# A change to a kernel

A Trainium2 kernel in raw Bass. Each change is traced through the code before it is run; then its result is given, and at the end why.

## The inputs

From the reference program:

~~~python
kernel_name = 'mk_gnn_preln_d4_gnn_r16_f4b2e1'
~~~

The reference program's inputs, by name, type and shape:

~~~text
x: float32 [6250, 128]
src: int32 [200000]
dst: int32 [200000]
edge_attr_16: float32 [200000, 16]
edge_type_8: int32 [200000]
L0_gnn_W_l: float32 [128, 128]
L0_gnn_b_l: float32 [128]
L0_gnn_W_r: float32 [128, 128]
L1_gnn_coeff: float32 [8, 2]
L1_gnn_W: float32 [3, 128, 128]
L1_gnn_h_bias: float32 [128]
L1_gnn_loop_weight: float32 [128, 128]
L2_gnn_Wq: float32 [128, 128]
L2_gnn_bq: float32 [128]
L2_gnn_Wk: float32 [128, 128]
L2_gnn_bk: float32 [128]
L2_gnn_Wv: float32 [128, 128]
L2_gnn_bv: float32 [128]
L2_gnn_We: float32 [16, 128]
L2_gnn_Wskip: float32 [128, 128]
L2_gnn_bskip: float32 [128]
L2_gnn_Wbeta: float32 [384, 1]
~~~

## The kernel

This version passes the check below. Parts that the changes do not touch are left out, as marked.

~~~python
import concourse.bass as bass
from concourse import mybir
from concourse.alu_op_type import AluOpType as ALU
from contextlib import ExitStack
F32 = mybir.dt.float32
I32 = mybir.dt.int32
U16 = mybir.dt.uint16
BF16 = mybir.dt.bfloat16
F16 = mybir.dt.float16
ACT = mybir.ActivationFunctionType
AX = mybir.AxisListType
ENGINE = mybir.EngineType
P = 128
N, D, E = 6250, 128, 200000
NB = -(-N // P)
# ... lines 16 to 18 left out
EP, EC = P, 1564
EH = EP // 2
# ... lines 21 to 29 stand in the diff
QW = D + QE + HEADS
CQ = EC // 4
K = 16
GC = 4
DEALS = EC // GC
GB = 4
RING = 4
# ... lines 37 to 39 left out
CHUNKS = SPANS * CT
NOWHERE = DEALS * P
LIFT = 1 << 14
LOW = 64
BINS = 64
ATTR = 17
LB = 7
# ... lines 47 to 52 stand in the diff
EVERY = P // LOADS
FIRST = 6
LISTED = (TILES // 4 - 2 - FIRST) // EVERY
# ... lines 56 to 59 left out
        self.eng, self.sem, self.n = eng, sem, 0
    def link(self, ins):
        ins.then_inc(self.sem, 1)
        self.n += 1
        self.eng.wait_ge(self.sem, self.n)
def wide(stat, rows=NB):
# ... lines 66 to 71 left out
        last = nc.vector.bn_stats(moments[:, b, :], src[:, b, :])
# ... lines 73 to 85 left out
        last = nc.vector.tensor_scalar(tmp[:, b, :], src[:, b, :], stat[:, 0, b:b + 1], stat[:, 1, b:b + 1], ALU.subtract, ALU.mult)
# ... lines 87 to 105 left out
def blocks_of(nc, engine, table, first, count, below=NB):
# ... lines 107 to 110 left out
def build(nc, x_in, src_in, dst_in, ea_in, et_in, wl_in, bl_in, wr_in, coeff_in, w1_in, hb_in, loop_in,
          wq_in, bq_in, wk_in, bk_in, wv_in, bv_in, we_in, wskip_in, bskip_in, wbeta_in, out):
    h_tab = nc.dram_tensor("h_tab", (NB * P, D), F32).ap()
    kv_tab = nc.dram_tensor("kv_tab", (NB * P, 2 * D), F32).ap()
    dealt_dst = nc.dram_tensor("dealt_dst", (TRASH * K + TILES * P, WD), BF16).ap()
    staged = nc.dram_tensor("staged", (NOWHERE + P, K * WS), I32).ap()
    by_src = nc.dram_tensor("by_src", (TILES * P, WS), I32).ap()
    by_dst = dealt_dst[TRASH * K:, :]
    listed_dst = nc.dram_tensor("listed_dst", (LISTED, P), I32).ap()
    with ExitStack() as keep:
# ... lines 121 to 126 stand in the diff
        def ranks_of(name, where):
            return (sb(f"chunk_{name}", [P, EC], F32, where), sb(f"slot_{name}", [P, EC], F32, where),
# ... lines 129 to 131 left out
        tmp = sb("tmp", [P, NB, D])
        stat = sb("stat", [P, 4, NB])
        moments = sb("moments", [P, NB, 6])
        ident = sb("ident", [P, P])
        place = sb("place", [P, P])
        minus = sb("minus", [P, P])
        before = sb("before", [P, P], F16)
        blk_dst = sb("blk_dst", [1, TILES], I32)
        blk_src = sb("blk_src", [1, TILES], I32)
# ... lines 141 to 145 left out
        eps = sb("eps", [P, 1])
        trash = sb("trash", [P, RING])
        with ExitStack() as edges:
            ranks_src = ranks_of("src", edges)
            words_src = sb("words_src", [P, EC, 2], F32, edges)
            chunk_row = sb("chunk_row", [P, CHUNKS], I32, edges)
            with ExitStack() as others:
# ... lines 153 to 158 left out
                done_with = rank_phase(nc, x_in, src_in, dst_in, et_in, x, h, tmp, moments, stat, ident, place, minus, before, lane, blk_dst, blk_src,
                                       ends_src, eps, trash, ranks_dst, ranks_src, words_dst, words_src, h_tab, by_dst, staged, first_done,
                                       shift, ends, rises, owner, chunk_no)
                done_with = deal_phase(nc, ranks_dst, shift, words_dst, place, trash, dealt_dst, sent_dst, done_with,
                                       ends, rises, owner, chunk_no, chunk_row)
            with ExitStack() as sums0:
                acc = sb("acc0", [P, NB, D + 1], F32, sums0)
# ... lines 166 to 172 stand in the diff
            of = Weights(nc, sums1)
            flat = tmp[:].rearrange("p b d -> p (b d)")
            scan = [flat[:, n * TILES:(n + 1) * TILES].unsqueeze(2) for n in range(3)]
            relation_phase(nc, acc, x, scan, place, minus, lane, ident, blk_dst, blk_src, by_dst, by_src, listed_dst, h_tab, done_with, coeff_in, of,
                           (w1_in, hb_in, loop_in, wq_in, bq_in, wk_in, bk_in, wv_in, bv_in, we_in, wskip_in, bskip_in, wbeta_in))
            with ExitStack() as heads:
                qtab = sb("qtab", [P, NB, QW], F32, heads)
                skip = tmp
                part = sb("guard_score", [P, 2, NB, HEADS], F32, heads)
                zs = sb("zs", [P, NB], F32, heads)
                project_phase(nc, acc, x, h, tmp, moments, stat, ident, eps, of, scan + [ends_src], code, kv_tab, qtab, skip, zs,
                              by_src, rep_row, rep, part, guard_rows)
                att = acc[:].rearrange("p b c -> p (b c)")[:, 0:NB * (D + HEADS)].rearrange(
# ... lines 186 to 192 stand in the diff
               shift, ends, rises, owner, chunk_no):
    with ExitStack() as own:
        sb = lambda name, shape, dt=F32: own.enter_context(nc.sbuf_tensor(name, list(shape), dt))
        done_with = []
        def sem(name):
            done_with.append(own.enter_context(nc.semaphore(name)))
            return done_with[-1]
# ... lines 200 to 204 left out
        onehot = [sb(f"onehot{s}", [P, EC], F16)[:] for s in range(2)]
        onehot += [after_zero[:, t * EC // 2:(t + 1) * EC // 2].bitcast(F16) for t in range(BINS_AHEAD - 2)]
        room = tmp[:].rearrange("p b d -> p (b d)")
# ... lines 208 to 226 left out
        tile_no = sb("tile_no", [BINS, TILES], F16)
# ... lines 228 to 242 left out
        oh_ready = [sem(f"onehot_ready{s}") for s in range(2)]
# ... lines 244 to 256 left out
        with nc.Block() as block:
# ... lines 258 to 459 left out
            def _(pe):
                pe.wait_ge(consts, 1)
                for turn in range(2):
# ... lines 463 to 508 left out
                        last = nc.tensor.matmul(banks[1][:, c, 0:CQ], last_lift[:], row_eq[:, cut], start=False, stop=True)
# ... lines 510 to 516 stand in the diff
class Fetcher:
    def __init__(self, nc, own, engine, tag, table, width, begin, lists=None, edges=None, room=None):
        self.nc, self.engine, self.table, self.begin, self.width = nc, engine, table, begin, width
        self.lists, self.edges = lists, edges
        if room is None:
            self.listed = [own.enter_context(nc.sbuf_tensor(f"{tag}_listed{n}", [1, P], I32))[:] for n in range(2)]
# ... lines 523 to 526 left out
        self.listed_ready, self.rows_ready = ([own.enter_context(nc.semaphore(f"{tag}_{name}_ready{n}")) for n in range(2)] for name in ("listed", "fetched"))
        self.semaphores = self.listed_ready + self.rows_ready
        self.count = (TILES // 4 - 2 - begin) // EVERY
# ... lines 530 to 534 left out
    def load_list(self, eng, n):
# ... lines 536 to 539 left out
        eng.dma_start(self.listed[n % 2], self.edges[t * P:(t + 1) * P, 0:1].rearrange("r w -> w r"),
                      allow_slow_non_contiguous=True).then_inc(self.listed_ready[n % 2], 16)
    def step(self, eng, q, freed):
        if q < self.begin or q - self.begin >= self.count * EVERY:
            return
        n, first = (q - self.begin) // EVERY, (q - self.begin) % EVERY * LOADS
        if q == self.begin:
            self.load_list(eng, 0)
        if first == 0:
# ... lines 549 to 551 left out
            if n + 1 < self.count:
                self.load_list(eng, n + 1)
        _, rows = self.nc.values_load_multi_w_load_instructions(
            self.listed[n % 2][0:1, first:first + LOADS], engines=(self.engine,), min_val=0, max_val=NB * P - 1,
            skip_runtime_bounds_check_because="the sort writes row numbers below NB * P")
        for r in range(LOADS):
# ... lines 558 to 564 stand in the diff
    with ExitStack() as own:
        sb = lambda name, shape, dt=F32: own.enter_context(nc.sbuf_tensor(f"{tag}_{name}", list(shape), dt))
        sem = lambda name: own.enter_context(nc.semaphore(f"{tag}_{name}"))
        words = [sb(f"words{b}", [P, T16, 3], I32) for b in range(3)]
# ... lines 569 to 584 stand in the diff
                blocks = tiles_of(sorted_edges, T16)
# ... lines 586 to 604 stand in the diff
                        pool.wait_ge(summed, pairs_of(q - RING))
                    k, at = q // Q16, q % Q16 * H
# ... lines 607 to 613 stand in the diff
            @block.vector
            def _(dve):
                def one_hots(q):
                    k, at = q // Q16, q % Q16 * H
                    if q >= RING:
# ... lines 619 to 632 stand in the diff
                    for j in range(H):
                        if j % 2 == 0:
                            dve.wait_ge(summed, pairs_of(q - 1) + j // 2 + 1)
                        if q * H + j > 0:
                            dve.wait_ge(added, q * H + j)
                        a = acc[:, bass.ds(blocks[j], 1), :]
                        nc.vector.tensor_tensor(a, a, sums[q % SUMS][:, j:j + 1, 0:P], ALU.add).then_inc(added, 1)
            @block.tensor
# ... lines 641 to 655 stand in the diff
                        done = nc.tensor.matmul(sums[q % SUMS][:, j, 0:P], of[j], onehot[b][:, j, :],
                                                start=True, stop=True)
                        if j % 2 == 1:
                            done.then_inc(summed, 1)
class Dealer:
    def __init__(self, nc, own, tag, ranks, carried, dt, span, place, table, sent, room=None):
        self.nc, self.carried, self.dt, self.span, self.place, self.table = nc, carried, dt, span, place, table
        self.chunk, self.slot, self.first, self.opened = ranks
        self.ints = 0 if dt == BF16 else 1
        sb = lambda name, shape, dt=F32: own.enter_context(nc.sbuf_tensor(f"{tag}_{name}", list(shape), dt))
        self.semaphores = []
        def sem(name):
            self.semaphores.append(own.enter_context(nc.semaphore(f"{tag}_{name}")))
            return self.semaphores[-1]
# ... lines 670 to 691 left out
        self.moves, table = ps("moves"), ps("table")
        self.places, self.iota = table, table[:, GB * GC * K:GB * GC * K + P]
        self.in_slot = table[:, 0:GB * GC * K].rearrange("p (c k) -> p c k", k=K)
        self.parted, self.framed, self.spread, self.laid = sem("parted"), sem("framed"), sem("spread"), sem("laid")
# ... lines 696 to 705 left out
        iota = self.iota[0:BINS, :].unsqueeze(1).to_broadcast([BINS, n, P])
        of = lambda table, at: table[:, at:at + n].unsqueeze(2).to_broadcast([BINS, n, P])
# ... lines 708 to 721 left out
        at = lo % GB * GC
        in_slot = self.in_slot[:, at:at + n, :]
        to = self.filled[b][:, 0:n, :].rearrange("p c (k w) -> p c k w", k=K)
        for first, last, of in words:
# ... lines 726 to 739 left out
        k, m, at = g // GB % 2, g // self.span % 2, g % self.span * GC
# ... lines 741 to 784 left out
        pair, count = g // 2 % (RING // 2), min(2, DEALS - g)
# ... lines 786 to 798 left out
        self.table = table.rearrange("(r k) w -> r (k w)", k=K)
# ... lines 800 to 804 left out
        self.onehot = [sb16(f"onehot_of{b}", [P, GB, P, GC]) for b in range(2)]
# ... lines 806 to 808 left out
        self.numbered = own.enter_context(nc.semaphore(f"{tag}_numbered"))
        self.semaphores.append(self.numbered)
        words = self.places[:, GB * GC * K:GB * GC * K + P * GC // 2]
        self.words_of_numbers, self.iota16 = words, words.bitcast(BF16).rearrange("p (j c) -> p j c", c=GC)
        self.iota = self.iota16[:, 0:K, 0]
# ... lines 814 to 818 left out
        for to, of, n in ((self.chunk16, self.chunk, EC), (self.first16, self.first, DEALS + 1), (self.opened16, self.opened, DEALS)):
# ... lines 820 to 833 left out
        iota = self.iota16[0:BINS, :, :]
        of = lambda table, at: table[:, at:at + GB].unsqueeze(1).to_broadcast([BINS, P, GB])
# ... lines 836 to 868 left out
        pool.indirect_dma_start(self.table, bass.IndirectOffsetOnAxis(ap=self.rows[:, r:r + 1], axis=0),
                                self.out[r].rearrange("p k w -> p (k w)"), None).then_inc(self.sent[r], 16)
# ... lines 871 to 874 left out
        self.nc, self.ends, self.rises, self.owner, self.chunk_no, self.chunk_row = nc, ends, rises, owner, chunk_no, chunk_row
        sb = lambda name, shape: own.enter_context(nc.sbuf_tensor(f"chunks_{name}", list(shape), F32))
        sem = lambda name: own.enter_context(nc.semaphore(f"chunks_{name}"))
# ... lines 878 to 885 left out
        own = self.owner[:, m * P:m * P + n]
# ... lines 887 to 953 left out
def sum_deal_phase(nc, acc, place, blk, sorted_edges, listed, table, ranks, words_src, ea_in, room, staged, sent, rows_ready, done_with,
                   x, bias, w_raw, wl_in, bl_in, wr_in):
    H, AHEAD, cols, WORDS = G // 2, 2, D + 1, 4
    QUADS = TILES // H
    BATCH = ATTR * GC
    with ExitStack() as own:
        sb = lambda name, shape, dt=F32: own.enter_context(nc.sbuf_tensor(f"l0_{name}", list(shape), dt))
        done_here = []
        def sem(name):
            done_here.append(own.enter_context(nc.semaphore(f"l0_{name}")))
            return done_here[-1]
# ... lines 965 to 967 left out
        words = [sb(f"words{b}", [P, T16, WD], BF16) for b in range(WORDS)]
        index = [sb(f"index{b}", [P, T16, 1], I32) for b in range(WORDS)]
        rows = [sb(f"rows{b}", [P, H, cols]) for b in range(RING)]
        onehot = [sb(f"onehot{b}", [P, H, P]) for b in range(RING)]
        sums = [own.enter_context(nc.psum_tensor(f"l0_sums{b}", [P, H, GAP], F32)) for b in range(2)]
        words_ready = [sem(f"words_ready{b}") for b in range(WORDS)]
        indexed, oh_ready, summed, added, cleared = sem("indexed"), sem("onehot_ready"), sem("pair_summed"), sem("added"), sem("cleared")
        w_loaded = sem("w_loaded")
        pairs_of = lambda q: 2 * (q + 1)
# ... lines 977 to 979 left out
        taken = lambda q: 0 if by_sp.number_at(q) is None else 1
        far_words, far_index = sb("far_words", [P, LISTED, 2], BF16), sb("far_index", [P, LISTED, 1], I32)
        far_loaded, far_indexed, far_stored = sem("far_loaded"), sem("far_indexed"), sem("far_stored")
        Q16 = T16 // H
        with nc.Block() as block:
            @block.sync
            def _(sp):
                blocks = tiles_of(sorted_edges, T16)
# ... lines 988 to 994 left out
                        sp.dma_start(attr[k % 2][part, 0:hi - lo, :], of[:, lo:hi, :]).then_inc(attr_ready[k % 2], 16)
# ... lines 996 to 1002 stand in the diff
                sp.dma_start(far_words[:], sorted_edges.rearrange("(t p) w -> p t w", p=P)[:, far:TILES:4 * EVERY, 0:2]).then_inc(far_loaded, 16)
                attributes(0)
                sp.wait_ge(far_indexed, 1)
                sp.dma_start(listed.rearrange("n p -> p n"), far_index[:].rearrange("p n a -> p (n a)"), allow_slow_non_contiguous=True).then_inc(far_stored, 16)
                for q in range(QUADS):
# ... lines 1008 to 1014 stand in the diff
                    if q % 2 == 1 and q - 1 < DEALS:
                        deal.store(sp, q - 1)
                    if q == 12:
                        sp.dma_start(w_raw[:, 0, :], wl_in).then_inc(w_loaded, 16)
                        sp.dma_start(w_raw[:, 1, :], wr_in).then_inc(w_loaded, 16)
# ... lines 1020 to 1023 left out
            def _(pool):
                for sem in done_with:
                    pool.sem_clear(sem)
                for q in range(QUADS):
                    b = q % RING
                    if q >= RING:
                        pool.wait_ge(summed, pairs_of(q - RING))
                    if q % Q16 == 0:
                        pool.wait_ge(indexed, q // Q16 + 1)
# ... lines 1033 to 1095 left out
            def _(pe):
                pe.wait_ge(cleared, 1)
                gathered = [0] * RING
                for q in range(QUADS):
# ... lines 1100 to 1102 left out
                    pe.wait_ge(oh_ready, q + 1)
                    gathered[b] += H - taken(q)
                    pe.wait_ge(rows_ready[b], 16 * gathered[b])
# ... lines 1106 to 1109 left out
                    for j in range(H):
                        if j % 2 == 0 and q >= 2:
                            pe.wait_ge(added, (q - 2) * H + j + 2)
                        done = nc.tensor.matmul(sums[q % 2][:, j, 0:cols], onehot[b][:, j, :], of[j],
                                                start=True, stop=True)
# ... lines 1115 to 1121 stand in the diff
        def sem(name):
            done_here.append(own.enter_context(nc.semaphore(f"l0n_{name}")))
            return done_here[-1]
        ps = lambda name: own.enter_context(nc.psum_tensor(f"l0n_{name}", [P, LB + 1, P], F32))
# ... lines 1126 to 1130 left out
        taken, turned, copied, product, summed = sem("taken"), sem("turned"), sem("copied"), sem("product"), sem("summed")
        var_ready, root_ready, centred, h_ready, h_stored = sem("var"), sem("root"), sem("centred"), sem("h_ready"), sem("h_stored")
        R = NB // LB
# ... lines 1134 to 1140 stand in the diff
            def _(sp):
                rows = h_tab.rearrange("(r b p) d -> r p b d", b=LB, p=P)
                lists = by_src.rearrange("(t s k) w -> s t (k w)", s=CT, k=K)
                for k in range(CHUNKS):
                    sp.wait_ge(fetch_ready[k % FETCH], 16 * (k // FETCH + 1))
                    m, n = k // CT, span_tiles(k // CT)
                    sp.dma_start(lists[k % CT, m * P:m * P + n], fetched[k % FETCH][0:n]).then_inc(fetch_stored[k % FETCH], 16)
# ... lines 1148 to 1155 left out
                for n in range(FETCH):
                    sp.wait_ge(fetch_stored[n], 16 * (-(-(CHUNKS - n) // FETCH)))
# ... lines 1158 to 1235 left out
class Weights:
    QS, ZS = D + QE + 1 + D, D + QE
    LOADS = 16
    def __init__(self, nc, own):
        self.nc = nc
        sb = lambda name, shape: own.enter_context(nc.sbuf_tensor(f"w_{name}", list(shape), F32))
        sem = lambda name: own.enter_context(nc.semaphore(f"w_{name}"))
# ... lines 1243 to 1250 left out
        sb = lambda name, shape: own.enter_context(self.nc.sbuf_tensor(f"w_{name}", list(shape), F32))
# ... lines 1252 to 1307 left out
def relation_phase(nc, acc, x, scan, place, minus, lane, ident, blk_dst, blk_src, by_dst, by_src, listed_dst, h_tab, done_with, coeff_in, of, weights_in):
    H, AHEAD, WORDS = G // 2, 2, 4
    QUADS, T4 = TILES // H, RING * H
    with ExitStack() as own:
        sb = lambda name, shape, dt=F32: own.enter_context(nc.sbuf_tensor(f"l1_{name}", list(shape), dt))
        sem = lambda name: own.enter_context(nc.semaphore(f"l1_{name}"))
        words = [sb(f"words{b}", [P, T16, WD], BF16) for b in range(WORDS)]
        places = [sb(f"places{b}", [P, T16, 2], I32) for b in range(WORDS)]
# ... lines 1316 to 1320 left out
        onehot = [sb(f"onehot{b}", [P, H, P], BF16) for b in range(RING)]
        weighted = [sb(f"weighted{b}", [P, H, BASES, P]) for b in range(RING)]
        onehot_s = [sb(f"onehot_s{b}", [P, H, P], BF16) for b in range(RING)]
        tile_no = sb("tile_no", [P, TILES, 1])
        power = sb("power", [P, T4, 2], I32)
        mark, found = sb("mark", [P, T4, 1]), sb("found", [P, T4, 1])
        cont, codes = scan[0], scan[1]
        numbers = scan[2].rearrange("p t a -> p (t a)")
        ones = sb("ones", [1, P])
        blk_f = codes.rearrange("p t a -> p (t a)")[0:1, :]
        sums = [own.enter_context(nc.psum_tensor(f"l1_sums{s}", [P, H, GAP], F32)) for s in range(2)]
        pick = own.enter_context(nc.psum_tensor("l1_pick", [P, T4, 32], F32))
        table = own.enter_context(nc.psum_tensor("l1_table", [P, 512], F32))
        iota, iota_s = table[:, 0:P], table[:, P:2 * P]
        coeff_of = table[:, 2 * P:2 * P + RELS * BASES].rearrange("p (r b) -> p b r", b=BASES)
        laid = sem("laid")
        ps_w = own.enter_context(nc.psum_tensor("l1_weights", [P, 512], F32))
        of.scratch(own)
        dready = [sem(f"words_ready{b}") for b in range(WORDS)]
        sready = [sem(f"places_ready{b}") for b in range(WORDS)]
        indexed, weighing, weighed, coeff_loaded = sem("indexed"), sem("weighing"), sem("weighed"), sem("coeff_loaded")
        rows_ready = [sem(f"rows_ready{b}") for b in range(RING)]
        scaled, summed, added, cleared = sem("scaled"), sem("pair_summed"), sem("added"), sem("cleared")
        oh_ready, ohs_ready, picked = sem("onehot_ready"), sem("onehot_s_ready"), sem("picked")
        decoded, links, kept, steps, numbered = sem("decoded"), sem("links"), sem("kept"), sem("steps"), sem("numbered")
        blk_ready, spread_out, read_out = sem("blk_ready"), sem("blocks_spread"), sem("read_out")
        spread = [sums[c // 2][:].rearrange("p (b j) w -> p b (j w)", b=2)[:, c % 2, 0:TILES // 4] for c in range(4)]
        pairs_of = lambda q: 2 * (q + 1)
        freed = lambda q: (summed, pairs_of(q))
        by_sp = Fetcher(nc, own, ENGINE.SP, "l1_sp", h_tab, D, FIRST, lists=listed_dst)
        taken = lambda q: 0 if by_sp.number_at(q) is None else 1
        Q16 = T16 // H
        with nc.Block() as block:
            @block.sync
            def _(sp):
# ... lines 1356 to 1374 stand in the diff
                nc.gpsimd.iota(tile_no[:].rearrange("p t a -> p (t a)"), pattern=[[CODE, TILES]], base=0, channel_multiplier=0,
                               allow_small_or_imprecise_dtypes=True).then_inc(numbered, 1)
                for q in range(QUADS):
                    b = q % RING
                    if q >= RING:
                        pool.wait_ge(summed, pairs_of(q - RING))
                    if q % Q16 == 0:
                        pool.wait_ge(indexed, q // Q16 + 1)
                    pool.nop(nofuse=True)
                    for j in range(H - taken(q)):
                        pool.indirect_dma_start(rows[b][:, j, :], None, h_tab,
                                                bass.IndirectOffsetOnAxis(ap=index[q // Q16 % WORDS][:, q % Q16 * H + j, :], axis=0)).then_inc(rows_ready[b], 16)
                for sem in done_with:
                    pool.sem_clear(sem)
            @block.scalar
            def _(act):
                for q in range(QUADS):
                    b = q % RING
                    if q >= RING:
                        act.wait_ge(summed, pairs_of(q - RING))
# ... lines 1395 to 1403 left out
            def _(dve):
# ... lines 1405 to 1422 left out
                def one_hots(q):
# ... lines 1424 to 1426 left out
                    one_hot(nc, onehot[s][:], iota, words[b][:, at:at + H, 2:3], H).then_inc(oh_ready, 1)
                    if q >= RING:
                        dve.wait_ge(picked, q - RING + 1)
                    if at == 0:
                        dve.wait_ge(sready[b], 16 * (q // Q16 // WORDS + 1))
                    one_hot(nc, onehot_s[s][:], iota_s, places[b][:].bitcast(F32)[:, at:at + H, 1:2], H).then_inc(ohs_ready, 1)
                def add_up(q):
                    blocks = blocks_of(nc, ENGINE.DVE, blk_dst, q * H, H)
                    for j in range(H):
                        if j % 2 == 0:
                            dve.wait_ge(summed, pairs_of(q - 1) + j // 2 + 1)
                        if q * H + j > 0:
                            dve.wait_ge(added, q * H + j)
                        a = acc[:, bass.ds(blocks[j], 1), :]
                        nc.vector.tensor_tensor(a, a, sums[q % 2][:, j:j + 1, :], ALU.add).then_inc(added, 1)
                    if q % 48 == 47 and q // 48 < NB // LB:
# ... lines 1443 to 1454 stand in the diff
                dve.wait_ge(coeff_loaded, 16)
                nc.vector.tensor_copy(table[:, 2 * P:2 * P + RELS * BASES], coeff[:].rearrange("p r b -> p (r b)"))
                nc.vector.tensor_copy(iota, place[:])
                nc.vector.tensor_copy(iota_s, minus[:]).then_inc(laid, 1)
                dve.wait_ge(laid, 1)
# ... lines 1460 to 1471 left out
                dve.wait_ge(numbered, 1)
                for q in range(QUADS):
                    if q % Q16 == 0 and q + 2 * Q16 < QUADS:
                        prepare(q // Q16 + 2)
# ... lines 1476 to 1482 stand in the diff
                    if q == 36:
                        of.vector_multiply(dve, ps_w)
            @block.tensor
            def _(pe):
# ... lines 1487 to 1492 left out
                gathered = [0] * RING
# ... lines 1494 to 1520 left out
    cont, codes, largest, ends_src = scan
# ... lines 1522 to 1525 left out
    for first in range(0, NB, G):
# ... lines 1527 to 1546 left out
        sb = lambda name, shape, dt=F32: own.enter_context(nc.sbuf_tensor(f"l2p_{name}", list(shape), dt))
        sem = lambda name: own.enter_context(nc.semaphore(f"l2p_{name}"))
# ... lines 1549 to 1554 left out
        turned, copied, product, summed = sem("turned"), sem("copied"), sem("product"), sem("summed")
# ... lines 1556 to 1684 left out
def attend_phase(nc, whole, acc, qtab, h, part, guard_rows, x, skip, ident, place, blk, by_src, kv_tab, moments, stat):
    T2, Q = 2 * G, G // 2
    SCALE = HC ** -0.5
    C = D + HEADS
    with ExitStack() as own:
        sb = lambda name, shape, dt=F32: own.enter_context(nc.sbuf_tensor(f"l2_{name}", list(shape), dt))
        sem = lambda name: own.enter_context(nc.semaphore(f"l2_{name}"))
        ps = lambda name, shape: own.enter_context(nc.psum_tensor(f"l2_{name}", shape, F32))
        AHEAD, SIZE = 8, Q * WS
        own_words = sb("words", [P, 4, SIZE], I32)
        lent = (moments[:].rearrange("p b c -> p (b c)").bitcast(I32), stat[:].rearrange("p n b -> p (n b)").bitcast(I32))
        flat_words = [own_words[:, n, :] for n in range(4)] + [lent[0][:, n * SIZE:(n + 1) * SIZE] for n in range(3)] + [lent[1][:, 0:SIZE]]
        words = [w.rearrange("p (t w) -> p t w", w=WS) for w in flat_words]
        kv = [sb(f"kv{s}", [P, G, 2 * D]) for s in range(2)]
        room, used = h[:].rearrange("p b d -> p (b d)"), [0]
        def carve(tiles, size):
            at = used[0]
            used[0] += tiles * size
            return room[:, at:at + tiles * size].rearrange("p (t c) -> p t c", t=tiles)
        onehot = [carve(G, P) for s in range(2)]
# ... lines 1705 to 1709 left out
        ps_t = [ps(f"ps_t{q}", [P, Q, P]) for q in range(2)]
        ps_q = [ps(f"ps_q{q}", [P, Q, GAP]) for q in range(2)]
        ps_s = ps("ps_s", [P, Q, GAP])
        one = sb("one", [P, 1])
        guard_steps, guard_ready = sem("guard_steps"), sem("guard_ready")
        words_ready = [sem(f"words_ready{b}") for b in range(AHEAD)]
# ... lines 1716 to 1722 stand in the diff
        laid_by = sem("laid_by")
        freed = lambda m: (laid_by, 16 * (by_sp.number_at(m) + 1))
        gathers_upto = lambda m: sum(Q - taken(n) for n in range(m % 4, m + 1, 4))
# ... lines 1726 to 1982 left out
def kernel(**inputs):
# ... lines 1984 to 1989 left out
    for name in _INS:
        a = _np.ascontiguousarray(inputs[name])
        arrays[f"in_{name}"] = a
        args.append(nc.dram_tensor(f"in_{name}", a.shape, _mybir.dt.from_np(a.dtype), kind="ExternalInput").ap())
# ... lines 1994 to 1997 left out
~~~

## The check

Each version is built for the chip and then run in the instruction-level simulator with its race detector on. The run must end, and the outputs must be finite and agree with the reference within bounds. A version can fail by a data race, a semaphore race, a deadlock, NaN or inf, wrong values, a read of memory that it has not written, or a refusal by the build. The simulator fills memory that was never written with NaN and refuses most reads of bytes that still belong to an earlier tile. The race detector takes semaphore waits and drains, with what follows from them, as order. Queue order serves between TensorE's matmuls and transposes, except in the row-tile case below; on another engine it does not order a compute instruction's write after an earlier compute instruction's read, whatever the distance. It also counts as data races, when nothing orders them, two engines on one PSUM bank and 32-partition quadrant, reads included; two matmuls from different row tiles of one tiling mode into one bank and quadrant; and two Pool instructions in which different Q7 cores both read or both write the same 16 partitions, the cores being counted from each operand's start partition. A wait on an engine's compute instruction covers its earlier compute instructions. Most reads of SBUF or PSUM bytes last written under another tensor's name are refused, padding included.

## Change 1, to the kernel above

~~~diff
--- before.py
+++ after.py
@@ -21,9 +21,8 @@
 C0, C1 = 1563, 1562
 NBIN = NB + 1
 G = 8
-TILES = -(-(E // P + NB) // (2 * G)) * 2 * G
-GROUPS = TILES // G
-ITERS = GROUPS // 2
+QUAD = 4
+TILES = -(-(E // P + NB) // QUAD) * QUAD
 WD, CS = 4, 2 + ED
 WS = CS + 1
 QE = HEADS * ED
@@ -47,6 +46,7 @@
 GAP = 256
 CODE = 512
 T16 = 16
+SIXTEENS = -(-TILES // T16)
 LN_EPS = 1e-5
 BINS_AHEAD = 4
 LOADS = 8
@@ -121,6 +121,7 @@
         first_done = keep.enter_context(nc.semaphore("first_done"))
         sent_dst, sent_src = ([keep.enter_context(nc.semaphore(f"sent_{name}{r}")) for r in range(RING)] for name in ("dst", "src"))
         guard_rows = keep.enter_context(nc.semaphore("guard_rows"))
+        fetch_ready = [keep.enter_context(nc.semaphore(f"l0n_fetch_ready{n}")) for n in range(6)]
         rows_ready = [keep.enter_context(nc.semaphore(f"l0_rows_ready{b}")) for b in range(RING)]
         def sb(name, shape, dt=F32, where=keep):
             return where.enter_context(nc.sbuf_tensor(name, list(shape), dt))
@@ -166,7 +167,7 @@
                 w_raw, bias0 = sb("w_raw", [P, 2, D], F32, sums0), sb("bias0", [P, D], F32, sums0)
                 done_with = sum_deal_phase(nc, acc, place, blk_dst, by_dst, listed_dst, h_tab, ranks_src, words_src, ea_in, tmp, staged, sent_src, rows_ready, done_with,
                                x, bias0, w_raw, wl_in, bl_in, wr_in)
-                done_with = mean_phase(nc, acc, x, h, tmp, moments, stat, ident, eps, w_raw, h_tab, words_src, chunk_row, staged, by_src, done_with)
+                done_with = mean_phase(nc, acc, x, h, tmp, moments, stat, ident, eps, w_raw, h_tab, words_src, chunk_row, staged, by_src, fetch_ready, done_with)
         with ExitStack() as sums1:
             acc = sb("acc1", [P, NB, 2 * D], F32, sums1)
             acc3 = acc[:].rearrange("p b c -> p (b c)")[:, 0:NB * D].rearrange("p (b c) -> p b c", c=D)
@@ -186,7 +187,7 @@
                     "p (b c) -> p b c", c=D + HEADS)
                 attend_phase(nc, acc, att, qtab, h, part, guard_rows, x, skip, ident, place, blk_src, by_src, kv_tab, moments, stat)
                 beta_phase(nc, att, skip, zs, x, h, qtab[:, :, 0:D], moments, stat, eps, of.wz[:], h_tab)
-            sum_phase(nc, "l3", acc3, minus, blk_src, by_src, h_tab)
+            sum_phase(nc, "l3", acc3, minus, blk_src, by_src, h_tab, h, ident, tmp, acc[:].rearrange("p b c -> p (b c)")[:, NB * D:])
             final_phase(nc, acc3, x, ident, out)
 def rank_phase(nc, x_in, src_in, dst_in, et_in, x, h, tmp, moments, stat, ident, place, minus, before, lane,
                blk_dst, blk_src, ends_src, eps, trash, ranks_dst, ranks_src, words_dst, words_src, h_tab, by_dst, staged, first_done,
@@ -510,7 +511,10 @@
                     last.then_inc(row_found, 1)
     return done_with
 def tiles_of(table, count):
-    return table.rearrange("(g j p) w -> g p j w", j=count, p=P)
+    tiles = table.rearrange("(t p) w -> p t w", p=P)
+    return [tiles[:, first:min(first + count, TILES), :] for first in range(0, TILES, count)]
+def tiles_in(k):
+    return min(T16, TILES - k * T16)
 def one_hot(nc, dve_out, place, places, tiles):
     return nc.vector.tensor_tensor(dve_out, place.unsqueeze(1).to_broadcast([P, tiles, P]),
                                    places.to_broadcast([P, tiles, P]), ALU.is_equal)
@@ -558,7 +562,7 @@
             eng.dma_start(self.rows[n % 2][first + r:first + r + 1, 0:self.table.shape[1]], self.table[bass.ds(rows[r], 1), :]).then_inc(self.rows_ready[n % 2], 16)
     def wait_rows(self, eng, n):
         eng.wait_ge(self.rows_ready[n % 2], 16 * P * (n // 2 + 1))
-def sum_phase(nc, tag, acc, place, blk, sorted_edges, table):
+def sum_phase(nc, tag, acc, place, blk, sorted_edges, table, h, ident, room_a, room_b):
     H, AHEAD, SUMS = G // 2, 2, 3
     Q16 = T16 // H
     QUADS = TILES // H
@@ -569,16 +573,38 @@
         rows = [sb(f"rows{b}", [P, H, D]) for b in range(RING)]
         onehot = [sb(f"onehot{b}", [P, H, P]) for b in range(RING)]
         sums = [own.enter_context(nc.psum_tensor(f"{tag}_sums{b}", [P, H, GAP], F32)) for b in range(SUMS)]
-        iota = own.enter_context(nc.psum_tensor(f"{tag}_iota", [P, P], F32))
+        table_ps = own.enter_context(nc.psum_tensor(f"{tag}_table", [P, 512], F32))
+        iota, key = table_ps[:, 0:P], table_ps[:, P:2 * P]
+        picked = own.enter_context(nc.psum_tensor(f"{tag}_picked", [P, 512], F32))
         laid = sem("laid")
         words_ready = [sem(f"words_ready{b}") for b in range(3)]
         rows_ready = [sem(f"rows_ready{b}") for b in range(RING)]
         oh_ready, summed, added, cleared = sem("onehot_ready"), sem("pair_summed"), sem("added"), sem("cleared")
         pairs_of = lambda q: 2 * (q + 1)
         freed = lambda q: (summed, pairs_of(q))
+        TURN, WINDOW, CHUNK = 19, 8, 7
+        COUNT = (QUADS - 1 - TURN - WINDOW - 2) // WINDOW + 1
+        used_at = lambda n: TURN + WINDOW * n + WINDOW + 2
+        picked_at = lambda q: (q - TURN - WINDOW - 2) // WINDOW if q >= used_at(0) and (q - used_at(0)) % WINDOW == 0 else None
+        turn_of = lambda q: divmod(q - TURN, WINDOW)
+        LOW = 32
+        half_a = room_a[:].rearrange("p b d -> p (b d)").bitcast(BF16)
+        half_b = room_b.bitcast(BF16)
+        terms = [half_a[:, b * 3 * D:(b + 1) * 3 * D] for b in range(LOW)] + [half_b[:, b * 3 * D:(b + 1) * 3 * D] for b in range(NB - LOW)]
+        terms_a = half_a[:, 0:LOW * 3 * D].rearrange("p (b k d) -> p b k d", k=3, d=D)
+        terms_b = half_b[:, 0:(NB - LOW) * 3 * D].rearrange("p (b k d) -> p b k d", k=3, d=D)
+        marks = [half_b[:, (NB - LOW) * 3 * D + r * CHUNK * P:(NB - LOW) * 3 * D + (r + 1) * CHUNK * P].rearrange("p (b e) -> p b e", e=P) for r in range(3)]
+        far_key, far_keyf = sb("far_key", [P, COUNT, 1], I32), sb("far_keyf", [P, COUNT, 1])
+        diagonal, ones, key16 = sb("diagonal", [P, P]), sb("key_ones", [P, P]), sb("key16", [P, P], U16)
+        node, put = sb("node", [P, NB]), [sb(f"put{n}", [P, D]) for n in range(2)]
+        far_loaded, far_ready, numbered = sem("far_loaded"), sem("far_ready"), sem("numbered")
+        split, rest_ready = sem("split"), sem("rest_ready")
+        diag_ready, key_made, keyed = sem("diag_ready"), sem("key_made"), sem("keyed")
+        marked, chunk_used, put_steps, put_ready = sem("marked"), sem("chunk_used"), sem("put_steps"), sem("put_ready")
         by_sp = Fetcher(nc, own, ENGINE.SP, f"{tag}_sp", table, D, 0, edges=sorted_edges)
         by_act = Fetcher(nc, own, ENGINE.Activation, f"{tag}_act", table, D, EVERY // 2, edges=sorted_edges)
         fetched_at = lambda q: [(f, f.number_at(q)) for f in (by_sp, by_act) if f.number_at(q) is not None]
+        taken = lambda q: len(fetched_at(q)) + (picked_at(q) is not None)
         with nc.Block() as block:
             @block.sync
             def _(sp):
@@ -586,19 +612,27 @@
                 def load_words(k):
                     if k >= 3:
                         sp.wait_ge(summed, pairs_of((k - 2) * Q16 - 1))
-                    sp.dma_start(words[k % 3][:], blocks[k][:, :, 0:3]).then_inc(words_ready[k % 3], 16)
+                    sp.dma_start(words[k % 3][:, 0:tiles_in(k), :], blocks[k][:, :, 0:3]).then_inc(words_ready[k % 3], 16)
                 for k in range(2):
                     load_words(k)
+                first = 4 * used_at(0) + 3
+                sp.dma_start(far_key[:], sorted_edges.rearrange("(t p) w -> p t w", p=P)[:, first:TILES:4 * WINDOW, 0:1][:, 0:COUNT, :], allow_slow_non_contiguous=True).then_inc(far_loaded, 16)
                 for q in range(QUADS):
-                    if q % Q16 == 0 and q // Q16 + 2 < TILES // T16:
+                    if q % Q16 == 0 and q // Q16 + 2 < SIXTEENS:
                         load_words(q // Q16 + 2)
                     by_sp.step(sp, q, freed)
             @block.scalar
             def _(act):
+                for k in range(3):
+                    if k:
+                        act.wait_ge(rest_ready, 2 * k)
+                    nc.scalar.activation(terms_a[:, :, k, :], h[:, 0:LOW, :], ACT.Copy).then_inc(split, 1)
+                    nc.scalar.activation(terms_b[:, :, k, :], h[:, LOW:NB, :], ACT.Copy).then_inc(split, 1)
                 for q in range(QUADS):
                     by_act.step(act, q, freed)
             @block.gpsimd
             def _(pool):
+                nc.gpsimd.iota(node[:], pattern=[[P, NB]], base=0, channel_multiplier=1, allow_small_or_imprecise_dtypes=True).then_inc(numbered, 1)
                 for q in range(QUADS):
                     b = q % RING
                     if q >= RING:
@@ -607,7 +641,7 @@
                     if at == 0:
                         pool.wait_ge(words_ready[k % 3], 16 * (k // 3 + 1))
                     pool.nop(nofuse=True)
-                    for j in range(H - len(fetched_at(q))):
+                    for j in range(H - taken(q)):
                         pool.indirect_dma_start(rows[b][:, j, :], None, table,
                                                 bass.IndirectOffsetOnAxis(ap=words[k % 3][:, at + j, 0:1], axis=0)
                                                 ).then_inc(rows_ready[b], 16)
@@ -619,14 +653,67 @@
                         dve.wait_ge(summed, pairs_of(q - RING))
                     if at == 0:
                         dve.wait_ge(words_ready[k % 3], 16 * (k // 3 + 1))
-                    one_hot(nc, onehot[q % RING][:], iota[:], words[k % 3][:].bitcast(F32)[:, at:at + H, 2:3], H).then_inc(oh_ready, 1)
+                    one_hot(nc, onehot[q % RING][:], iota, words[k % 3][:].bitcast(F32)[:, at:at + H, 2:3], H).then_inc(oh_ready, 1)
                 nc.vector.memset(acc[:], 0.0).then_inc(cleared, 1)
-                nc.vector.tensor_copy(iota[:], place[:]).then_inc(laid, 1)
+                nc.vector.memset(ones[:], 1.0)
+                nc.vector.tensor_copy(iota, place[:]).then_inc(laid, 1)
                 dve.wait_ge(laid, 1)
                 for q in range(AHEAD):
                     one_hots(q)
                 dve.wait_ge(cleared, 1)
+                def split_off(k):
+                    dve.wait_ge(split, 2 * k + 2)
+                    nc.vector.tensor_tensor(h[:, 0:LOW, :], h[:, 0:LOW, :], terms_a[:, :, k, :], ALU.subtract).then_inc(rest_ready, 1)
+                    nc.vector.tensor_tensor(h[:, LOW:NB, :], h[:, LOW:NB, :], terms_b[:, :, k, :], ALU.subtract).then_inc(rest_ready, 1)
+                def lay_key(n):
+                    dve.wait_ge(far_ready, 1)
+                    dve.wait_ge(key_made, n)
+                    nc.vector.tensor_scalar(diagonal[:], ident[:], far_keyf[:, n, :], None, ALU.mult).then_inc(diag_ready, 1)
+                def take_key(n):
+                    dve.wait_ge(key_made, n + 1)
+                    dve.wait_ge(marked, CHUNK * n)
+                    nc.vector.tensor_copy(key16[:], key).then_inc(keyed, 1)
+                def mark(n, c):
+                    at = CHUNK * n + c
+                    if c == 0:
+                        dve.wait_ge(keyed, n + 1)
+                    if at == 0:
+                        dve.wait_ge(numbered, 1)
+                    if at >= 3:
+                        dve.wait_ge(chunk_used, at - 2)
+                    for j in range(CHUNK):
+                        b = c * CHUNK + j
+                        last = nc.vector.tensor_scalar(marks[at % 3][:, j, :], key16[:], node[:, b:b + 1], None, ALU.is_equal)
+                    last.then_inc(marked, 1)
+                def put_together(n):
+                    dve.wait_ge(chunk_used, CHUNK * (n + 1))
+                    if n >= 2:
+                        dve.wait_ge(summed, pairs_of(used_at(n - 2)))
+                    to = put[n % 2][:]
+                    nc.vector.tensor_copy(to, picked[:, 2 * D:3 * D]).then_inc(put_steps, 1)
+                    dve.wait_ge(put_steps, 2 * n + 1)
+                    nc.vector.tensor_tensor(to, to, picked[:, D:2 * D], ALU.add).then_inc(put_steps, 1)
+                    dve.wait_ge(put_steps, 2 * n + 2)
+                    nc.vector.tensor_tensor(to, to, picked[:, 0:D], ALU.add).then_inc(put_ready, 1)
+                def pick_step(q):
+                    n, c = turn_of(q + 3)
+                    if c == 0 and 0 <= n < COUNT:
+                        lay_key(n)
+                    n, c = turn_of(q + 1)
+                    if c == 0 and 0 <= n < COUNT:
+                        take_key(n)
+                    n, c = turn_of(q)
+                    if c == 0 and 0 <= n - 1 < COUNT:
+                        put_together(n - 1)
+                    if c < CHUNK and 0 <= n < COUNT:
+                        mark(n, c)
                 for q in range(QUADS):
+                    if q in (3, 6):
+                        split_off(q // 3 - 1)
+                    if q == 9:
+                        dve.wait_ge(far_loaded, 16)
+                        nc.vector.tensor_copy(far_keyf[:], far_key[:]).then_inc(far_ready, 1)
+                    pick_step(q)
                     if q + AHEAD < QUADS:
                         one_hots(q + AHEAD)
                     blocks = blocks_of(nc, ENGINE.DVE, blk, q * H, H)
@@ -641,15 +728,41 @@
             def _(pe):
                 pe.wait_ge(cleared, 1)
                 gathered = [0] * RING
+                def spread_key(n):
+                    pe.wait_ge(diag_ready, n + 1)
+                    pe.wait_ge(keyed, n)
+                    nc.tensor.matmul(key, ones[:], diagonal[:], start=True, stop=True).then_inc(key_made, 1)
+                def pick(n, c):
+                    at = CHUNK * n + c
+                    if at == 0:
+                        pe.wait_ge(split, 6)
+                    if c == 0 and n:
+                        pe.wait_ge(put_ready, n)
+                    pe.wait_ge(marked, at + 1)
+                    for j in range(CHUNK):
+                        b = c * CHUNK + j
+                        last = nc.tensor.matmul(picked[:, 0:3 * D], marks[at % 3][:, j, :], terms[b], start=(b == 0), stop=(b == NB - 1))
+                    last.then_inc(chunk_used, 1)
+                def pick_step(q):
+                    n, c = turn_of(q + 2)
+                    if c == 0 and 0 <= n < COUNT:
+                        spread_key(n)
+                    n, c = turn_of(q - 1)
+                    if c < CHUNK and 0 <= n < COUNT:
+                        pick(n, c)
                 for q in range(QUADS):
                     b = q % RING
+                    pick_step(q)
                     pe.wait_ge(oh_ready, q + 1)
-                    gathered[b] += H - len(fetched_at(q))
+                    gathered[b] += H - taken(q)
                     pe.wait_ge(rows_ready[b], 16 * gathered[b])
                     of = [rows[b][:, j, :] for j in range(H)]
                     for fetcher, n in fetched_at(q):
                         fetcher.wait_rows(pe, n)
                         of[H - 1] = fetcher.rows[n % 2]
+                    if picked_at(q) is not None:
+                        pe.wait_ge(put_ready, picked_at(q) + 1)
+                        of[H - 1] = put[picked_at(q) % 2][:]
                     for j in range(H):
                         if j % 2 == 0 and q >= SUMS:
                             pe.wait_ge(added, (q - SUMS) * H + j + 2)
@@ -996,7 +1109,7 @@
                 def load(k):
                     if k >= WORDS:
                         sp.wait_ge(summed, pairs_of((k - WORDS + 1) * Q16 - 1))
-                    sp.dma_start(words[k % WORDS][:], blocks[k]).then_inc(words_ready[k % WORDS], 16)
+                    sp.dma_start(words[k % WORDS][:, 0:tiles_in(k), :], blocks[k]).then_inc(words_ready[k % WORDS], 16)
                 for k in range(WORDS):
                     load(k)
                 far = 4 * by_sp.quad_of(0) + 3
@@ -1008,7 +1121,7 @@
                     if q == FIRST:
                         sp.wait_ge(far_stored, 16)
                     by_sp.step(sp, q, freed)
-                    if q % Q16 == 2 and WORDS <= q // Q16 + WORDS - 1 < TILES // T16:
+                    if q % Q16 == 2 and WORDS <= q // Q16 + WORDS - 1 < SIXTEENS:
                         load(q // Q16 + WORDS - 1)
                     if q % ATTR == 8 and q // ATTR + 1 < DEALS // ATTR:
                         attributes(q // ATTR + 1)
@@ -1115,7 +1228,7 @@
                         if j % 2 == 1:
                             done.then_inc(summed, 1)
     return deal.semaphores + done_here
-def mean_phase(nc, acc, x, h, tmp, moments, stat, ident, eps, w_raw, h_tab, room, chunk_row, staged, by_src, done_with):
+def mean_phase(nc, acc, x, h, tmp, moments, stat, ident, eps, w_raw, h_tab, room, chunk_row, staged, by_src, fetch_ready, done_with):
     with ExitStack() as own:
         sb = lambda name, shape, dt=F32: own.enter_context(nc.sbuf_tensor(f"l0n_{name}", list(shape), dt))
         done_here = []
@@ -1134,7 +1247,7 @@
         FETCH = 6
         flat = room[:].rearrange("p c w -> p (c w)").bitcast(I32)
         fetched = [flat[:, n * K * WS:(n + 1) * K * WS] for n in range(FETCH)]
-        fetch_ready, fetch_stored = ([sem(f"{name}{n}") for n in range(FETCH)] for name in ("fetch_ready", "fetch_stored"))
+        fetch_stored = [sem(f"fetch_stored{n}") for n in range(FETCH)]
         SHARE = -(-CHUNKS // R)
         with nc.Block() as block:
             @block.sync
@@ -1356,19 +1469,19 @@
                 sp.dma_start(coeff[:].rearrange("p r b -> p (r b)"),
                              coeff_in.rearrange("r b -> (r b)").unsqueeze(0).to_broadcast([P, RELS * BASES])).then_inc(coeff_loaded, 16)
                 blocks_d, blocks_s = tiles_of(by_dst, T16), tiles_of(by_src, T16)
-                for k in range(TILES // T16):
+                for k in range(SIXTEENS):
                     if k == WORDS:
                         of.sync(sp, *weights_in)
                     b, served = k % WORDS, (k - WORDS + 1) * Q16
                     if k >= WORDS:
                         sp.wait_ge(oh_ready, served)
-                    sp.dma_start(words[b][:], blocks_d[k]).then_inc(dready[b], 16)
+                    sp.dma_start(words[b][:, 0:tiles_in(k), :], blocks_d[k]).then_inc(dready[b], 16)
                     if k >= WORDS:
                         sp.wait_ge(ohs_ready, served)
-                    sp.dma_start(places[b][:], blocks_s[k][:, :, 1:3]).then_inc(sready[b], 16)
+                    sp.dma_start(places[b][:, 0:tiles_in(k), :], blocks_s[k][:, :, 1:3]).then_inc(sready[b], 16)
                     for q in range((k - WORDS + 1) * Q16, (k - WORDS + 2) * Q16):
                         by_sp.step(sp, q, freed)
-                for q in range((TILES // T16 - WORDS + 1) * Q16, QUADS):
+                for q in range((SIXTEENS - WORDS + 1) * Q16, QUADS):
                     by_sp.step(sp, q, freed)
             @block.gpsimd
             def _(pool):
@@ -1443,12 +1556,13 @@
                         here = part_of(q // 48)
                         nc.vector.tensor_tensor(x[:, here, :], x[:, here, :], of.bias1[:].unsqueeze(1).to_broadcast([P, LB, D]), ALU.add)
                 def keep_edges(r):
-                    dve.wait_ge(picked, (r + 1) * RING)
+                    n = min(T4, TILES - r * T4)
+                    dve.wait_ge(picked, min((r + 1) * RING, QUADS))
                     nc.vector.tensor_scalar(power[:], pick[:, :, 0:2].bitcast(I32), 23, None, ALU.logical_shift_right).then_inc(decoded, 1)
                     dve.wait_ge(decoded, r + 1)
                     own_links.link(nc.vector.scalar_tensor_tensor(mark[:], power[:, :, 1:2], 2.0, power[:, :, 0:1], ALU.mult, ALU.max))
-                    own_links.link(nc.vector.scalar_tensor_tensor(found[:], mark[:], 0.0, tile_no[:, r * T4:(r + 1) * T4, :], ALU.is_gt, ALU.mult))
-                    nc.vector.tensor_tensor(codes[:, r * T4:(r + 1) * T4, :], found[:], mark[:], ALU.add).then_inc(kept, 1)
+                    own_links.link(nc.vector.scalar_tensor_tensor(found[:, 0:n, :], mark[:, 0:n, :], 0.0, tile_no[:, r * T4:r * T4 + n, :], ALU.is_gt, ALU.mult))
+                    nc.vector.tensor_tensor(codes[:, r * T4:r * T4 + n, :], found[:, 0:n, :], mark[:, 0:n, :], ALU.add).then_inc(kept, 1)
                 nc.vector.memset(ones[:], 1.0)
                 nc.vector.tensor_copy(blk_f, blk_src[:]).then_inc(blk_ready, 1)
                 nc.vector.memset(acc[:], 0.0).then_inc(cleared, 1)
@@ -1476,7 +1590,7 @@
                     if q + AHEAD < QUADS:
                         one_hots(q + AHEAD)
                     add_up(q)
-                    if q % RING == RING - 1:
+                    if q % RING == RING - 1 or q == QUADS - 1:
                         keep_edges(q // RING)
                     if q == 32:
                         of.vector_turn(dve, ch, ps_w)
@@ -1716,7 +1830,7 @@
         kv_ready = [sem(f"kv_ready{b}") for b in range(4)]
         names = ("onehot_ready", "flipped", "flip_copied", "queried", "multiplied", "scored", "exped", "msg_ready", "summed", "added", "steps", "apart_ready")
         oh_ready, flipped, flip_copied, queried, multiplied, scored, exped, msg_ready, summed, added, steps, apart_ready = (sem(n) for n in names)
-        HALVES = 2 * GROUPS
+        HALVES = TILES // Q
         by_sp = Fetcher(nc, own, ENGINE.SP, "l2_sp", kv_tab, 2 * D, 4, edges=by_src,
                         room=whole[:].rearrange("p b c -> p (b c)")[:, NB * C:])
         taken = lambda m: 0 if by_sp.number_at(m) is None else 1
~~~

### Trace

1. Hunks in order.
- Constants: `TILES` rounds to 4, not 16; `GROUPS`, `ITERS` go; `SIXTEENS` is new.
- `fetch_ready` (6 semaphores) moves to `keep` and is passed to `mean_phase`.
- `sum_phase` gains `h`, `ident`, `tmp` and the tail of `acc1`.
- `tiles_of` returns clipped slices; `tiles_in` is new.
- `sum_phase`: PSUM `table_ps` (holding `iota` and `key`) and `picked`; bf16 `terms`, `marks`; `far_key`, `diagonal`, `ones`, `key16`, `node`, `put`; 12 semaphores; new SP, ACT, Pool, DVE and PE work.
- `sum_deal_phase`, `relation_phase`: clipped word loads, `SIXTEENS`, a partial `keep_edges`.
- `attend_phase`: `HALVES = TILES // Q`.

2. Constants. E // P = 1562, NB = 49, sum 1611. Old TILES = 1616, new TILES = 1612. QUADS = 403, SIXTEENS = 101, `tiles_in(100)` = 12, HALVES = 403 (was 404). `TILES // 4` = 403 fits a 512-column bank for `spread`. LISTED = (403-2-6)//16 = 24, as with 404: (396)//16 = 24. The loops of `attend_phase` are left out, so the odd HALVES cannot be traced.

3. Pick schedule. COUNT = (403-1-19-8-2)//8+1 = 373//8+1 = 47. `used_at(n)` = 29+8n, last 397 < 403. `picked_at(405)` would be 47, beyond QUADS. `far_key`: first = 119, step 32, up to 1612 gives 47 tiles (last 1591 = 4·397+3). Shapes agree. Does a picked quad coincide with a fetched quad, both replacing `of[H - 1]`? Picked quads are 5 mod 8; `number_at` is left out, so this stays open.

4. PSUM space in `sum_phase`. Each `sums` is 4·256·4 = 4096 B, two banks, times 3 = 6 banks. `table_ps` is 512 fp32, one bank; `picked` one bank. Total 8 of 8. It fits exactly, and `iota` (columns 0:128) and `key` (128:256) share one bank.

5. SBUF views. `terms_a`: 32·384 = 12288 bf16 of 12544 in `tmp`. `half_b` holds 6272 fp32 = 12544 bf16; `terms_b` 17·384 = 6528, `marks` 3·896 = 2688, end 9216. ACT writes `terms` under the names `tmp` and `acc1` before PE's `split >= 6`. DVE writes `marks` before `marked`. `acc3` covers columns 0:6272 only, disjoint from the tail.

6. Split chain. ACT k=0 raises `split` to 2; DVE at q=3 waits `split >= 2`, raises `rest_ready` to 2; ACT k=1 waits 2, `split` 4; DVE at q=6 waits 4, `rest_ready` 4; ACT k=2 waits 4, `split` 6. Reads and writes of `h` alternate in order. Does ACT's delay block the fetcher? DVE reaching q=6 needs PE through quad 5; `by_act` begins at q=8 (EVERY = 16), so its rows are needed later. No cycle forms there.

7. Operands. `key` matmul is fp32 `ones` by fp32 `diagonal`, 128 columns. The `picked` matmul is bf16 by bf16, 384 columns in one bank, `start` at b=0 only, `stop` at b=48, and no other group writes that bank. `put_together` takes one PSUM input per instruction. `key16` holds values below 6272, exact in uint16. `ones` is covered by the wait `laid >= 1` on a later DVE instruction and by `diag_ready`.

8. Who touches the `table_ps` bank? DVE reads `iota` in every `one_hots(q + AHEAD)`. PE writes `key` in `spread_key(n)` at q+2-19 = 8n, that is q = 17+8n. Both span all 128 partitions. The Trainium skill, PSUM — Partial Sum Buffer, states that two engines on one bank and quadrant collide even on disjoint columns, so this pair needs a semaphore order.

9. Run n=0 on DVE. `lay_key(0)` is at q+3-19 = 0, q=16: `tensor_scalar(diagonal...)` raises `diag_ready` to 1. Next on DVE comes `one_hots(18)`, after `dve.wait_ge(summed, pairs_of(14))`, then the adds of quad 16. At q=17, `pick_step` does nothing (`turn_of(20)` = (0,1), `turn_of(18)` = (-1,7), `turn_of(17)` = (-1,6)), then `one_hots(19)` after `summed >= pairs_of(15)` = 32. At q=18, `take_key(0)` waits `key_made >= 1`.

10. Run n=0 on PE. At q=17 `pick_step(q)` precedes `pe.wait_ge(oh_ready, q + 1)`. `spread_key(0)` waits `diag_ready >= 1` and `keyed >= 0`. What PE knows of DVE: `oh_ready >= 17` from q=16 (through `one_hots(16)`), `added` up to (16-3)·4+4 = 56 (quad 13), and `diag_ready`, which covers DVE instructions up to `lay_key(0)`, so `one_hots(17)`, issued at q=15. It does not cover `one_hots(18)`, issued after `lay_key(0)`.

11. Is `one_hots(18)` ordered after the matmul instead? Its waits are `summed >= 30` (quad 14) and earlier DVE waits on `summed` for quad 15; the `key` matmul follows quad 16 on PE. None covers it. Its words wait falls only at `at == 0`: 18 % 4 = 2, no wait. So the PE write to `key` and the DVE read of `iota` in `one_hots(18)` are unordered in both directions.

12. `one_hots(19)` at q=17: DVE has by then waited `summed` up to `pairs_of(15)+2` = 34, the end of quad 16. The `key` matmul is issued after those matmuls, so this wait does not reach it. A second unordered read. From q=18, `key_made >= 1` orders later reads. The pattern repeats at q = 17+8n for n up to 46 (q=385, `one_hots(386)`, `one_hots(387)`): `keyed >= n` covers only `take_key(n-1)`, issued earlier still.

13. The other new pairs. `diagonal` rewrite waits `key_made >= n`. `key` rewrite waits `keyed >= n`. `key16` rewrite waits `marked >= 7n`. `marks[at % 3]` waits `chunk_used >= at - 2`. `picked`: DVE reads after `chunk_used >= 7(n+1)`; PE restarts after `put_ready >= n`. For n=0: marks at q=19..25, picks at PE q=20..26, `put_together(0)` at q=27, `pick(1,0)` at q=28, use at q=29. `put[n % 2]` waits `summed` for `used_at(n-2)`. These close, and each wait points to an earlier step, so no cycle shows.

14. Partial tail in earlier phases. `keep_edges(100)` at q=402: n = 1612-1600 = 12, waits `picked >= 403`. `power` still reads all 16 rows of `pick`; rows 12:16 were written in round 99, so they are written bytes, and `found`, `codes` use 0:12 only. The SP loop of `relation_phase` steps quads to (100-4+2)·4 = 392, then from (101-3)·4 = 392 to 403, with no gap. `prepare` and the index conversion in `sum_deal_phase` are left out; a full read of `words[0]` at k=100 finds rows from k=96.

15. `fetch_ready` now lives in `keep` and leaves `done_here`, so no later `sem_clear` touches it; SP's waits count from 0 in its only phase. Clearing fewer semaphores adds no race on the printed lines.

16. Weighing. Space and printed operands hold, and the earlier phases show no fault on the printed lines; the odd HALVES and `number_at` remain untraced. The fault that the printed lines establish is in steps 10 to 12: TensorE writes `key` while VectorE may read `iota` in the same PSUM bank and quadrants, with no semaphore path either way, independent of schedule. The forecast is a data race at q=17 of `sum_phase`, between `spread_key(0)` and `one_hots(18)`.

Verdict before the run: it fails with a data race (chance of passing: 6 in 100).

### Result

The version failed with a data race.

~~~text
PsumBankConflict: PSUM bank conflict (core 0): PE WRITE(l3_table) and the earlier DVE READ(l3_table) both use PSUM bank 6, partitions 0-31, and nothing orders them: the earlier instruction is DVE instruction #12826 and engine PE is only synchronized with DVE instructions through #12825.
Prior Instruction I-260870 : DVE TensorTensor wait:S[l3_pair_summed]>=30 out=[dt.float32@l3_onehot2_set:[[512, 128], [1, 512]]] in=[dt.float32@l3_table_set:[[512, 128], [0, 4], [1, 128]], dt.float32@l3_words1_set+26:[[48, 128], [3, 4], [0, 128]]] op=AluOpType.is_equal  update:S[l3_onehot_ready]++1
Current Instruction I-281794 :  PE Matmult wait:S[l3_keyed]>=0 out=[dt.float32@l3_table_set+128:[[512, 128], [1, 128]]] in=[dt.float32@l3_diagonal_set:[[128, 128], [1, 128]], dt.float32@l3_key_ones_set:[[128, 128], [1, 128]]] start_tensor_calc=True stop_tensor_calc=True tile_size=(128, 128) tile_position=(0, 0)  update:S[l3_key_made]++1
~~~

## Trying a fix

Steps 8 to 12 found this fault. Earlier DVE read #12826 of `l3_table` carries `l3_pair_summed` >= 30, so it is `one_hots(18)`; PE's `key` matmul carries `l3_keyed` >= 0, so it is `spread_key(0)`. PE's knowledge stops at #12825. A repair must order the bank in both directions; the one tried here puts PE after `one_hots(18)`, and DVE's `one_hots(19)` after the matmul, for every turn.

~~~diff
--- before.py
+++ after.py
@@ -700,4 +700,7 @@
                     if c == 0 and 0 <= n < COUNT:
                         lay_key(n)
+                    n, c = turn_of(q + 2)
+                    if c == 0 and 0 <= n < COUNT:
+                        dve.wait_ge(key_made, n + 1)
                     n, c = turn_of(q + 1)
                     if c == 0 and 0 <= n < COUNT:
@@ -732,4 +735,5 @@
                     pe.wait_ge(diag_ready, n + 1)
                     pe.wait_ge(keyed, n)
+                    pe.wait_ge(oh_ready, TURN + WINDOW * n)
                     nc.tensor.matmul(key, ones[:], diagonal[:], start=True, stop=True).then_inc(key_made, 1)
                 def pick(n, c):
~~~

At q = 17+8n, TensorE waits for `oh_ready` 19+8n, raised by `one_hots(18+8n)` one DVE step earlier. VectorE then waits for `key_made` n+1 before `one_hots(19+8n)`. Thus the bank passes over and back. No cycle shows: the matmul needs only DVE work through step 16+8n, and the next count of each semaphore follows the new waits. No space is added. The remaining risk is a second fault in the unprinted `number_at` or the odd `HALVES`. Chance of passing: 80 in 100.

The patched version passed the check.

The pass confirms that the two waits together order TensorE and VectorE on the shared bank; neither was tested alone, and the patched version was not run on a chip. The patch cures the fault and keeps all of the change. It gives up an overlap: `one_hots(19 + 8n)` can no longer run before the `key` matmul, which follows quad 16+8n on TensorE. The "must" of the try holds only while `iota` and `key` share a bank: a version in which `one_hot` reads `place` in SBUF, from which `iota` is copied, would part them, and was not tried.

## Why change 1 failed

The rule comes from the message and the Trainium skill, PSUM — Partial Sum Buffer: two engines on one bank and quadrant need an order, even on disjoint columns. Before the change no matmul wrote the `iota` bank: in the loop VectorE alone touched it, so its reads needed no order against TensorE.

By that page an overlap on a chip raises `PSUM_COLLISION` and mostly gives the reader wrong data (not run).

The trace in hindsight. Steps 8, 10 and 11 decided it, and they hold. Steps 2, 3, 6, 14 and 15 rested partly on left-out lines (`attend_phase` loops, `number_at`, `prepare`). The patched version leaves the odd HALVES, the picked quads and the partial tail unchanged, so those doubts close for the simulator. The second read, `one_hots(19)`, was not reported; the patched version keeps it in the same bank, behind the wait for `key_made`.

To carry over. When a new matmul output is packed into spare columns of a PSUM bank that another engine reads or writes in the loop, list every access by that engine to the same 32-partition quadrants of the bank between the instruction the matmul waits on and the first wait on its completion; disjoint columns give no protection.
